# A change to a kernel

A Trainium2 kernel in raw Bass. Each change is traced through the code before it is run; then its result is given, and at the end why.

## The inputs

From the reference program:

~~~python
kernel_name = 'mk_seq_postln_d1_jaxref_r8_e421c1'
~~~

The reference program's inputs, by name, type and shape:

~~~text
L0_attn_x: float32 [4, 256, 512]
L0_attn_wq: float32 [512, 512]
L0_attn_wk: float32 [512, 512]
L0_attn_wv: float32 [512, 512]
L0_attn_wo: float32 [512, 512]
L0_ffn_w_gate: float32 [1376, 512]
L0_ffn_w_up: float32 [1376, 512]
L0_ffn_w_down: float32 [512, 1376]
~~~

## The kernel

This version passes the check below. Parts that the changes do not touch are left out, as marked.

~~~python
import concourse.bass as bass
from concourse import mybir
from contextlib import ExitStack
F32 = mybir.dt.float32
F32R = mybir.dt.float32r
BF16 = mybir.dt.bfloat16
ALU = mybir.AluOpType
ACT = mybir.ActivationFunctionType
P = 128
B, T, C, H, D = 4, 256, 512, 32, 16
INTER = 1376
NI = -(-INTER // P)
NT = T // P
NTT = B * NT
NC = C // P
SW = 3 * P
BIG = 1.0e30
HUGE = 3.0e38
SLOT = 8 * D
SROWS = 6 * D
QPAIR = 2
OCT = 8
PAIRS = H // QPAIR
OCTS = H // OCT
NP = B * PAIRS
NO = B * OCTS
NQ = NP // 2
MROWS = SROWS + 2 * OCT
Q_AT = (slice(0, 3), slice(3, 6, 2), slice(4, 5))
K_AT = (slice(2, 5), slice(1, 6, 4), slice(0, 1))
PIECE1, PIECE2 = 2, 5
QUARTER = 0.25
TO_HALVES = 2.0 ** 23 - 512
TO_WHOLES = 1024 - QUARTER
FROM_WHOLES = -(2.0 ** 23 + 512)
EPS = 1e-5
HALF = 512
NHALF = B * T // HALF
K_ID = 0
K_MASK = K_ID + P
K_ROT = K_MASK + 2 * P
K_HALF = K_ROT + 4 * NT
NK = K_HALF + 1
LAG_ST, LAG_PV, LAG_M = 7, 10, 5
STEPS = NP + LAG_PV - 1
R_PTS = 8
DENSE = [("proj", m, 0, (0, 1, 4, 5, 0, 1)[m], -1, 0) for m in range(6)] + [("proj", 4 + t, 1, t, -1, 0) for t in range(NT)]
TURN = []
for b in range(B):
    g = b * PAIRS
    if b:
        DENSE += [("outp", 1, b - 2, 1, g, 2)] if b > 1 else []
    if b + 1 < B:
        DENSE += [("proj", m, b + 1, m % 2, g + 1 + 2 * m, 2) for m in range(6 if b else 4)]
    else:
        DENSE += [("yt", 0, 0, 0, g, 1), ("yt", 1, 0, 1, g + 2, 1), ("yt", 2, 0, 0, g + 3, 1), ("yt", 3, 0, 1, g + 4, 1)]
        DENSE += [(kind, n, 0, int(kind == "up"), g + 5 + 3 * n + (kind == "up"), 2) for n in range(3) for kind in ("gate", "up")]
    if b:
        DENSE += [("outp", 0, b - 1, 0, g + 14, 2)]
        TURN += [(kind, n, b - 1, g + at) for kind, n, at in (("back", 0, 1), ("back", 1, 3), ("chan", 0, 5), ("back", 2, 9), ("back", 3, 11), ("chan", 1, 13))]
DENSE += [("outp", 1, B - 2, 1, NP, 2), ("yt", 4, 0, 0, NP + 4, 1), ("yt", 5, 0, 1, NP + 5, 1),
          ("outp", 0, B - 1, 0, STEPS, 0), ("outp", 1, B - 1, 1, STEPS, 0), ("yt", 6, 0, 0, STEPS, 0), ("yt", 7, 0, 1, STEPS, 0)]
TURN += [("back", 0, B - 1, NP + 1), ("back", 1, B - 1, NP + 3), ("chan", 0, B - 1, NP + 5),
         ("back", 2, B - 1, STEPS), ("back", 3, B - 1, STEPS), ("chan", 1, B - 1, STEPS)]
GU_STEPS = (3 * PAIRS - 1, 3 * PAIRS + 1, 3 * PAIRS + 5, 3 * PAIRS + 7)
EARLY = 3
def chunks(item):
    return NC if item[0] in ("proj", "outp", "gate", "up") else 1
def ended(g):
    return [i for i in DENSE if i[5] and i[4] + i[5] - 1 == g]
def turned(g):
    return [i for i in TURN if i[3] == g]
UNITS = [(0, c, 1) for c in range(NC)] + [(w, c, 2) for w in (1, 2, 3) for c in range(0, NC, 2)]
def layer(nc, xT, x, wqkvo, wgu, wd, consts, out):
    ctx = ExitStack()
    with ctx:
        def sb(name, shape, dt, where=ctx):
            return where.enter_context(nc.sbuf_tensor(name, shape, dt))
        K = sb("K", [P, NK], F32)
        ident = K[:, K_ID:K_ID + P]
        Y03 = sb("Y03", [P, 4 * C], F32)
        XH, XR, XL = [None] * 2, [None] * 2, [None] * 2
# ... lines 83 to 90 left out
        def y_tile(t):
            return (Y03, Y47)[t // 4][:, (t % 4) * C:(t % 4 + 1) * C]
        ph1 = ctx.enter_context(ExitStack())
        WQH = sb("WQH", [P, 3, NC, C], F32R, ph1)
        WQL = sb("WQL", [P, 3, NC, C], F32R, ph1)
        XH[0] = sb("XH0", [P, NC, T], F32R, ph1)
        with ExitStack() as phx:
            XR[0] = sb("XR0", [P, NC, T], F32, phx)
        XL[0] = sb("XL0", [P, NC, T], F32R, ph1)
        T1 = sb("T1", [P, C], F32, ph1)
        RQ = sb("RQ", [P, 4, C], F32, ph1)
        QS = sb("QS", [P, 2, NT, H // 2 * P], BF16, ph1)
        QT = [sb(f"QT{o}", [P, 2, OCT, T], BF16, ph1) for o in range(OCTS)]
        with ExitStack() as ph0:
            w_raw = sb("w_raw", [P, 4, NC, C], F32, ph0)
        PTS = sb("PTS", [P, R_PTS, SW], F32, ph1)
        OT = sb("OT", [P, H // 4, T], F32, ph1)
        ON = sb("ON", [P, NT, C], F32, ph1)
        OH = sb("OH", [P, NC, T], F32R, ph1)
        OL = sb("OL", [P, NC, T], F32R, ph1)
        V = sb("V", [P, 2, NT, H, 32], F32, ph1)
        WOH = sb("WOH", [P, NC, C], F32R, ph1)
        WOL = sb("WOL", [P, NC, C], F32R, ph1)
        RES = sb("RES", [P, NT, C], F32, ph1)
        MT = sb("MT", [P, 2, T], BF16, ph1)
        MP = sb("MP", [P, 2, NT, 2, OCT], BF16, ph1)
        nb = sb("nb", [P, 2, NT, OCT], F32, ph1)
        identb = sb("identb", [P, NT, P], BF16, ph1)
        maskb = sb("maskb", [P, NT, P], BF16, ph1)
        SM = sb("SM", [P, 2, SW], F32, ph1)
        rden = sb("rden", [P, 4, H // 2], F32, ph1)
        mv = sb("mv", [P, NT, 8], F32, ph1)
        st = sb("st", [P, NT, 6], F32, ph1)
        ph1.close()
        with ExitStack() as ph3:
            d_sb = sb("d_sb", [P, 2, C], F32, ph3)
# ... lines 127 to 132 left out
        NS = 4
        GH = sb("GH", [P, NS, 2 * NC * P], F32R)
        GL = sb("GL", [P, NS, 2 * NC * P], F32R)
        gu_raw = sb("gu_raw", [P, 2, 2 * NC * P], F32)
        YH = [sb("YH0", [P, NC, HALF], F32R)]
        YL = [sb("YL0", [P, NC, HALF], F32R)]
# ... lines 139 to 147 left out
        IQ = sb("IQ", [P, NI * B * T], F32R)
        DH = sb("DH", [P, NI, C], F32R)
        DL = sb("DL", [P, NI, C], F32R)
        bank = [ctx.enter_context(nc.psum_tensor(f"bank{i}", [P, 512], F32)) for i in range(4)]
        s_pair = ctx.enter_context(nc.psum_tensor("s_pair", [P, 2, 512], F32))
        st_pair = ctx.enter_context(nc.psum_tensor("st_pair", [P, 2, 512], F32))
        bank += [s_pair[:, 0, :], s_pair[:, 1, :], st_pair[:, 0, :], st_pair[:, 1, :]]
        bAV, bTR = bank[2], bank[3]
        bD, bG, bU = bank[2:4], bank[4:6], bank[6:8]
# ... lines 157 to 162 left out
        S = {n: ctx.enter_context(nc.semaphore("s_" + n)) for n in names}
        block = ctx.enter_context(nc.Block())
        def wait(eng, name, value):
            if not (isinstance(value, int) and value <= 0):
                eng.wait_ge(S[name], value)
        def slots(n, m, half, at):
            a, t = divmod(m, NT)
            return QS[:, a, t, :].rearrange("p (h k d) -> p h k d", k=8, d=D)[:, :, at, :]
        def rotated(m, half):
            heads = slice(half * (H // 2), (half + 1) * (H // 2))
            return RQ[:, m, :].rearrange("p (h o d) -> p h o d", o=1, d=D)[:, heads, :, :]
        @block.sync
        def _(sp):
            def load_xt(b):
                wait(sp, "proj", (b - 1) * 4)
                wait(sp, "vals", (b - 1) * NT)
                sp.dma_start(XR[b % 2][:, :, :], xT[b].rearrange("(c p) t -> p c t", p=P)).then_inc(S[f"xt_in{b % 2}"], 16)
            def load_xn(b):
                wait(sp, "y_out", b * NT)
                sp.dma_start(RES[:, :, :], x[b].rearrange("(t p) c -> p t c", p=P)).then_inc(S["xn_in"], 16)
            def stacks(k):
                b, o = divmod(k, OCTS)
                wait(sp, "stt", 4 * (k - OCTS) + 4)
                for a in range(2):
                    for t in range(NT):
                        sp.wait_ge(S["lo"], b * 8 + (o // 2) * 4 + a * NT + t + 1)
                        sp.dma_start_transpose(QT[o][:, a, :, t * P:(t + 1) * P],
                                               QS[:, a, t, (o % 2) * OCT * P:(o % 2 + 1) * OCT * P]).then_inc(S[f"stk{o}"], 16)
            def load_gu(i, slot):
                sp.wait_ge(S["vals"], NT * B)
                wait(sp, "gu_lo", i - 1)
                sp.dma_start(gu_raw[:, slot, :], wgu[bass.ds(i, 1)].rearrange("o p n -> p (o n)")).then_inc(S[f"gu_in{slot}"], 16)
            def load_wd(i, slot):
                wait(sp, "wd_lo", i - 1)
                sp.dma_start(wd_raw[:, slot, :], wd[bass.ds(i, 1)].rearrange("o p n -> p (o n)")).then_inc(S[f"wd_in{slot}"], 16)
# ... lines 198 to 243 left out
        def _(pool):
            for i in range(2):
                nc.gpsimd.memset(V[:, i, :, :, :], 0.0).then_inc(S["v_init"], 1)
                pool.wait_ge(S["v_init"], 2 * i + 1)
                nc.gpsimd.memset(V[:, i, :, :, D:D + 1], 1.0).then_inc(S["v_init"], 1)
            def split_gu(i, raw, slot):
                pool.wait_ge(S["gu_hi"], i + 1)
                nc.gpsimd.tensor_tensor(GL[:, slot, :], gu_raw[:, raw, :], GH[:, slot, :].bitcast(F32), ALU.subtract).then_inc(S["gu_lo"], 1)
            def split_wd(i, slot):
                pool.wait_ge(S["wd_hi"], i + 1)
                at = bass.ds(i, 1)
                nc.gpsimd.tensor_tensor(DL[:, at, :].rearrange("p o n -> p (o n)"), wd_raw[:, slot, :],
                                        DH[:, at, :].rearrange("p o n -> p (o n)").bitcast(F32), ALU.subtract).then_inc(S["wd_lo"], 1)
            def x_lo(n):
                pool.wait_ge(S["xh"], n)
                nc.gpsimd.tensor_tensor(XL[n % 2][:, :, :], XR[n % 2][:, :, :], XH[n % 2][:, :, :].bitcast(F32), ALU.subtract).then_inc(S["xl"], 1)
            def rest(n, half, m):
                pool.wait_ge(S["hi"], n * 8 + half * 4 + m + 1)
                nc.gpsimd.tensor_tensor(rotated(m, half), rotated(m, half), slots(n, m, half, slice(PIECE1, PIECE1 + 1)), ALU.subtract).then_inc(S["rest"], 1)
            def rstd(n, t):
                pool.wait_ge(S["ln_var"], n * NT + t + 1)
                nc.gpsimd.tensor_tensor(mv[:, t, 3:4], mv[:, t, 2:3], K[:, K_HALF:K_HALF + 1], ALU.pow).then_inc(S["ln_rstd"], 1)
            for m in range(4):
                rest(0, 0, m)
            for g in range(STEPS):
                b, s = divmod(g, PAIRS)
                if b < B:
                    for m in {1: [0], 2: [1, 2], 3: [3]}.get(s, []):
                        rest(b, 1, m)
                if b + 1 < B:
                    for m in {9: [0, 1], 10: [2], 11: [3]}.get(s, []):
                        rest(b + 1, 0, m)
                if b + 2 < B and s == 13:
                    x_lo(b + 2)
                if b > 1 and s in (0, 2):
                    rstd(b - 2, s // 2)
                if g in GU_STEPS:
                    i = GU_STEPS.index(g)
                    split_gu(i, i % 2, i)
# ... lines 283 to 301 left out
        def _(act):
            def w_hi(u):
                w, c, n = UNITS[u]
                act.wait_ge(S[f"w_in{u}"], 16)
                nc.scalar.activation(WQH[:, w, c:c + n, :] if w < 3 else WOH[:, c:c + n, :], w_raw[:, w, c:c + n, :], ACT.Copy).then_inc(S["w_hi"], 1)
            def x_hi_first(c):
                act.wait_ge(S[f"x_in{c}"], 16)
                nc.scalar.activation(XH[0][:, c, :], XR[0][:, c, :], ACT.Copy).then_inc(S["xh0"], 1)
            def x_hi(n):
                act.wait_ge(S[f"xt_in{n % 2}"], (n + 1) // 2 * 16)
                wait(act, "proj", (n - 1) * 4)
                wait(act, "vals", (n - 1) * NT)
                nc.scalar.activation(XH[n % 2][:, :, :], XR[n % 2][:, :, :], ACT.Copy).then_inc(S["xh"], 1)
            def sine(n, m, at):
                a, t = divmod(m, NT)
                act.wait_ge(S["proj"], n * 4 + m + 1)
                wait(act, "rope", n * 4 + m)
                sin = K[:, K_ROT + 4 * t + 2 * a + 1:K_ROT + 4 * t + 2 * a + 2]
                nc.scalar.activation(T1[:, :], bank[at][:, :], ACT.Copy, scale=sin).then_inc(S["t1"], 1)
            def values(n, t, at):
                act.wait_ge(S["vals"], n * NT + t + 1)
                wait(act, "pv", (n - 1) * (H // 4))
                act.wait_ge(S["v_init"], 4)
                nc.scalar.activation(V[:, n % 2, t, :, 0:D], bank[at][:, :].rearrange("p (h d) -> p h d", d=D), ACT.Copy).then_inc(S["v_sb"], 1)
            def first_piece(n, half, m):
                act.wait_ge(S["rope"], n * 4 + m + 1)
                for i in range(2):
                    wait(act, f"stk{i}" if half else f"stk{2 + i}", 64 * (n + half))
                at = (Q_AT, K_AT)[m // NT][0]
                nc.scalar.activation(slots(n, m, half, at), rotated(m, half).broadcast_to((P, H // 2, 3, D)), ACT.Copy).then_inc(S["hi"], 1)
            def second_piece(n, half, m):
                act.wait_ge(S["rest"], n * 8 + half * 4 + m + 1)
                at = (Q_AT, K_AT)[m // NT][1]
                nc.scalar.activation(slots(n, m, half, at), rotated(m, half).broadcast_to((P, H // 2, 2, D)), ACT.Copy).then_inc(S["mid"], 1)
            def max_out(g):
                act.wait_ge(S["mt_t"], g + 1)
                wait(act, f"mq{g % 2}", 16 * (g // 2))
                nc.scalar.activation(MT[0:2 * OCT, g % 2, :], bAV[0:2 * OCT, T:T + P].bitcast(BF16), ACT.Copy).then_inc(S["mt_c"], 1)
                act.wait_ge(S["mt_c"], g + 1)
                act.dma_start(QT[g % OCTS][SROWS:MROWS, 0, :, :],
                              MT[0:2 * OCT, g % 2, :].rearrange("p (o t) -> p o t", o=1).broadcast_to((2 * OCT, OCT, T))).then_inc(S[f"mq{g % 2}"], 16)
            def exps(p):
                act.wait_ge(S["stt"], p + 1)
                wait(act, "pv", (2 * p - R_PTS) // 4 + 1)
                u = 2 * p % R_PTS
                nc.scalar.activation(PTS[:, u:u + 2, :], st_pair[:, :, 0:SW], ACT.Exp, scale=-1.0).then_inc(S["pr"], 1)
            def pv_out(q):
                act.wait_ge(S["pv"], q + 1)
                n, g = divmod(q, H // 4)
                wait(act, "ob", n * 4 - (NT if g < H // 8 else 0))
                nc.scalar.activation(OT[:, g, :], bAV[:, 0:T], ACT.Copy).then_inc(S["ot"], 1)
            def chan_hi(n, k):
                act.wait_ge(S["oT"], n * 2 + k + 1)
                wait(act, "yp", n * NT)
                nc.scalar.activation(OH[:, 2 * k:2 * k + 2, :], bTR[:, :].rearrange("p (c t) -> p c t", c=2), ACT.Copy).then_inc(S["oh"], 1)
            def y_hi(t, at):
                half, r = divmod(t, NTT // NHALF)
                act.wait_ge(S["yt"], t + 1)
                nc.scalar.activation(YH[half][:, :, r * P:(r + 1) * P], bank[at][:, :].rearrange("p (c t) -> p c t", c=NC), ACT.Copy).then_inc(S["yh"], 1)
            def evacuate(item):
                kind, n, b, at = item[:4]
                if kind == "proj" and n < 4:
                    sine(b, n, at)
                elif kind == "proj":
                    values(b, n - 4, at)
                elif kind == "yt":
                    y_hi(n, at)
                elif kind == "gate":
                    act.wait_ge(S["g_mm"], n + 1)
                    act.wait_ge(S["lo"], 8 * B)
                    nc.scalar.activation(f_sil[:, n, :], bank[at][:, :], ACT.Copy).then_inc(S["gu_out"], 1)
                elif kind == "up":
                    act.wait_ge(S["u_mm"], n + 1)
                    for i in range(OCTS):
                        act.wait_ge(S[f"stk{i}"], 64 * B)
                    nc.scalar.activation(f_v[:, n, :], bank[at][:, :], ACT.Copy).then_inc(S["gu_out"], 1)
            def split_gu(i, raw, slot, used):
                act.wait_ge(S[f"gu_in{raw}"], (i - raw) * 8 + 16)
                wait(act, "u_mm", used)
                nc.scalar.activation(GH[:, slot, :], gu_raw[:, raw, :], ACT.Copy).then_inc(S["gu_hi"], 1)
            def split_wd(i, slot):
                act.wait_ge(S[f"wd_in{slot}"], (i - slot) * 8 + 16)
                nc.scalar.activation(DH[:, bass.ds(i, 1), :].rearrange("p o n -> p (o n)"), wd_raw[:, slot, :], ACT.Copy).then_inc(S["wd_hi"], 1)
            for c in range(NC):
                act.dma_start(w_raw[:, 0, c, :], wqkvo[0, c * P:(c + 1) * P]).then_inc(S[f"w_in{c}"], 16)
# ... lines 387 to 389 left out
            w_hi(4)
            w_hi(5)
            act.wait_ge(S["k_in"], 16)
            for name, dst, at in (("ident", identb, K_ID), ("mask", maskb, K_MASK + P)):
                twice = K[:, at:at + P].rearrange("p (o k) -> p o k", o=1).broadcast_to((P, NT, P))
                nc.scalar.activation(dst[:, :, :], twice, ACT.Copy).then_inc(S[name], 1)
            for m in range(4):
                sine(0, m, DENSE[m][3])
                if m == 0:
                    w_hi(6)
                    w_hi(7)
                first_piece(0, 0, m)
                if m == 1:
                    x_hi(1)
                if m:
                    second_piece(0, 0, m - 1)
            second_piece(0, 0, 3)
            for t in range(NT):
                values(0, t, t)
            w_hi(8)
            w_hi(9)
            for t in range(NT):
                values(1, t, t)
            for g in range(STEPS):
                b, s = divmod(g, PAIRS)
                if LAG_M <= g <= NP + 1 and (g - LAG_M) % 4 == 0:
                    max_out((g - LAG_M) // 4)
                if LAG_ST <= g < NP + LAG_ST:
                    exps(g - LAG_ST)
                if g >= LAG_PV and g % 2 == 0:
                    pv_out((g - LAG_PV) // 2)
                if b < B:
                    for m in {1: [0], 2: [1, 2], 3: [3]}.get(s, []):
                        first_piece(b, 1, m)
                        if m:
                            second_piece(b, 1, m - 1)
                    if s == 3:
                        second_piece(b, 1, 3)
                if b + 1 < B:
                    for m in {9: [0, 1], 10: [2], 11: [3]}.get(s, []):
                        first_piece(b + 1, 0, m)
                        if m:
                            second_piece(b + 1, 0, m - 1)
                    if s == 11:
                        second_piece(b + 1, 0, 3)
                if b + 2 < B and s == 12:
                    x_hi(b + 2)
                for item in turned(g):
                    if item[0] == "chan":
                        chan_hi(item[2], item[1])
                for item in ended(g):
                    evacuate(item)
                if g in GU_STEPS:
                    i = GU_STEPS.index(g)
                    split_gu(i, i % 2, i, 0)
            def silu(n, slot):
                src = f_sil[:, slot, :] if isinstance(n, int) and n < EARLY else bG[slot][:, :]
                act.wait_ge(S["g_mm"], n + 1)
                if isinstance(n, int) and n < EARLY:
                    act.wait_ge(S["gu_out"], 2 * n + 1)
                elif isinstance(n, int) and n < 4:
                    act.wait_ge(S["uv"], n - 1)
                nc.scalar.activation(f_sil[:, slot, :], src, ACT.Silu, scale=1.0 / 128).then_inc(S["sil"], 1)
            def magnitude_and_sign(n):
                act.wait_ge(S["f_clip"], n + 1)
                nc.scalar.activation(f_a[:, :], f_c[:, :], ACT.Abs).then_inc(S["f_abs"], 1)
                nc.scalar.activation(f_s[:, :], f_c[:, :], ACT.Sign).then_inc(S["f_sgn"], 1)
            silu(0, 0)
            silu(1, 1)
            chan_hi(B - 1, 1)
            silu(2, 2)
            magnitude_and_sign(0)
            silu(3, 1)
            for item in DENSE[-2:]:
                evacuate(item)
            magnitude_and_sign(1)
            act.wait_ge(S["y_out"], NTT)
            magnitude_and_sign(2)
            split_wd(0, 0)
# ... lines 469 to 490 left out
            for t in range(NTT):
                r = t % 2
                act.wait_ge(S["dn"], t + 1)
                if t >= 2:
                    act.wait_ge(S["o_clip"], t - 1)
                nc.scalar.activation(d_sb[:, r, :], bD[r][:, :], ACT.Copy, scale=128.0).then_inc(S["d_out"], 1)
                act.wait_ge(S["o_clip"], t + 1)
                nc.scalar.activation(d_a[:, r, :], d_c[:, r, :], ACT.Abs).then_inc(S["o_abs"], 1)
                nc.scalar.activation(d_s[:, r, :], d_c[:, r, :], ACT.Sign).then_inc(S["o_sgn"], 1)
        @block.vector
        def _(dve):
            def w_lo(u):
                w, c, n = UNITS[u]
                dve.wait_ge(S["w_hi"], u + 1)
                c = slice(c, c + n)
                hi, lo = (WQH[:, w, c, :], WQL[:, w, c, :]) if w < 3 else (WOH[:, c, :], WOL[:, c, :])
                nc.vector.tensor_tensor(lo, w_raw[:, w, c, :], hi.bitcast(F32), ALU.subtract).then_inc(S["w_lo"], 1)
            def rotate(n, m, at):
                a, t = divmod(m, NT)
                dve.wait_ge(S["t1"], n * 4 + m + 1)
                wait(dve, "lo", (n - 1) * 8 + 4 + m + 1)
                cos = K[:, K_ROT + 4 * t + 2 * a:K_ROT + 4 * t + 2 * a + 1]
                src = bank[at][:, :].rearrange("p (h e d) -> p h e d", e=2, d=D // 2)
                sn = T1[:, :].rearrange("p (h e d) -> p h e d", e=2, d=D // 2)
                dst = RQ[:, m, :].rearrange("p (h e d) -> p h e d", e=2, d=D // 2)
                nc.vector.scalar_tensor_tensor(out=dst[:, :, 0, :], in0=src[:, :, 0, :], scalar=cos, in1=sn[:, :, 1, :],
                                               op0=ALU.mult, op1=ALU.subtract)
                nc.vector.scalar_tensor_tensor(out=dst[:, :, 1, :], in0=src[:, :, 1, :], scalar=cos, in1=sn[:, :, 0, :],
                                               op0=ALU.mult, op1=ALU.add).then_inc(S["rope"], 1)
            def third_piece(n, half, m):
                dve.wait_ge(S["mid"], n * 8 + half * 4 + m + 1)
                at = (Q_AT, K_AT)[m // NT][2]
                nc.vector.tensor_tensor(slots(n, m, half, at), rotated(m, half), slots(n, m, half, slice(PIECE2, PIECE2 + 1)), ALU.subtract).then_inc(S["lo"], 1)
            def maximum(p):
                dve.wait_ge(S["sc"], p + 1)
                g, u = divmod(2 * p, OCT)
                if u == 0:
                    wait(dve, "mp", g - 1)
                for half in range(2):
                    for t, cols in ((0, slice(0, P)), (1, slice(P, SW))):
                        above = K[:, K_MASK + P:K_MASK + 2 * P] if t == 0 else K[:, K_MASK:K_MASK + 2 * P]
                        last = nc.vector.tensor_tensor_reduce(out=SM[:, half, cols], in0=s_pair[:, half, cols], in1=above, scale=1.0, scalar=HUGE,
                                                              op0=ALU.add, op1=ALU.min, accum_out=nb[:, g % 2, t, u + half:u + half + 1])
                last.then_inc(S["mx"], 1)
            def max_pieces(g):
                dve.wait_ge(S["mx"], 4 * g + 4)
                wait(dve, "mt_t", g - 1)
                r = g % 2
                nc.vector.tensor_scalar(MP[:, r, :, 0, :], nb[:, r, :, :], -1.0, None, ALU.mult).then_inc(S["mp0"], 1)
                dve.wait_ge(S["mp0"], g + 1)
                nc.vector.scalar_tensor_tensor(out=MP[:, r, :, 1, :], in0=nb[:, r, :, :], scalar=-1.0, in1=MP[:, r, :, 0, :],
                                               op0=ALU.mult, op1=ALU.subtract).then_inc(S["mp"], 1)
            def normalise(n, u):
                half, t = divmod(u, NT)
                dve.wait_ge(S["ob"], n * 4 + u + 1)
                src = bTR[:, :].rearrange("p (h d) -> p h d", d=32)
                r = rden[:, u, :].rearrange("p (h o) -> p h o", o=1)
                nc.vector.reciprocal(r, src[:, :, D:D + 1]).then_inc(S["rd"], 1)
                wait(dve, "oT", n * 2)
                dve.wait_ge(S["rd"], n * 4 + u + 1)
                nc.vector.tensor_tensor(ON[:, t, half * (C // 2):(half + 1) * (C // 2)].rearrange("p (h d) -> p h d", d=D),
                                        src[:, :, 0:D], r.broadcast_to((P, H // 2, D)), ALU.mult).then_inc(S["on"], 1)
            def chan_lo(n, k):
                dve.wait_ge(S["oh"], n * 2 + k + 1)
                nc.vector.tensor_tensor(OL[:, 2 * k:2 * k + 2, :], bTR[:, :].rearrange("p (c t) -> p c t", c=2),
                                        OH[:, 2 * k:2 * k + 2, :].bitcast(F32), ALU.subtract).then_inc(S["ol"], 1)
            def residual(n, t, at):
                dve.wait_ge(S["xn_in"], n * 16 + 16)
                dve.wait_ge(S["yp"], n * NT + t + 1)
                nc.vector.tensor_tensor(RES[:, t, :], bank[at][:, :], RES[:, t, :], ALU.add).then_inc(S["res"], 1)
                dve.wait_ge(S["res"], n * NT + t + 1)
                nc.vector.bn_stats(st[:, t, :], RES[:, t, :]).then_inc(S["ln_dve"], 1)
                dve.wait_ge(S["ln_dve"], n * 2 * NT + 2 * t + 1)
                nc.vector.bn_aggr(mv[:, t, 0:2], st[:, t, :]).then_inc(S["ln_dve"], 1)
                dve.wait_ge(S["ln_dve"], n * 2 * NT + 2 * t + 2)
                nc.vector.tensor_scalar(mv[:, t, 2:3], mv[:, t, 1:2], EPS, None, ALU.add).then_inc(S["ln_var"], 1)
            def layernorm(n, t):
                dve.wait_ge(S["ln_rstd"], n * NT + t + 1)
                nc.vector.tensor_scalar(y_tile(n * NT + t), RES[:, t, :], mv[:, t, 0:1], mv[:, t, 3:4],
                                        ALU.subtract, ALU.mult).then_inc(S["y_out"], 1)
            def y_lo(t, at):
                half, r = divmod(t, NTT // NHALF)
                dve.wait_ge(S["yh"], t + 1)
                nc.vector.tensor_tensor(YL[half][:, :, r * P:(r + 1) * P], bank[at][:, :].rearrange("p (c t) -> p c t", c=NC),
                                        YH[half][:, :, r * P:(r + 1) * P].bitcast(F32), ALU.subtract).then_inc(S["yl"], 1)
            def use(item):
                kind, n, b, at = item[:4]
                if kind == "proj" and n < 4:
                    rotate(b, n, at)
                elif kind == "back":
                    normalise(b, n)
                elif kind == "chan":
                    chan_lo(b, n)
                elif kind == "outp":
                    residual(b, n, at)
                elif kind == "yt":
                    y_lo(n, at)
            strips = QS[:, :, :, :].rearrange("p a t (h k) -> p (a t) h k", k=P)
            nc.vector.memset(strips[:, :, :, SROWS:P], 0.0).then_inc(S["pads"], 1)
            dve.wait_ge(S["pads"], 1)
            own = QS[:, 1, :, :].rearrange("p t (o h k) -> p t o h k", h=OCT, k=P)
            for h in range(OCT):
                last = nc.vector.memset(own[:, :, :, h, SROWS + h:SROWS + h + OCT + 1:OCT], 1.0)
            last.then_inc(S["pads"], 1)
            for c in range(NC):
                dve.wait_ge(S["xh0"], c + 1)
                nc.vector.tensor_tensor(XL[0][:, c, :], XR[0][:, c, :], XH[0][:, c, :].bitcast(F32), ALU.subtract).then_inc(S["xl0"], 1)
                w_lo(c)
            w_lo(4)
            w_lo(5)
            dve.wait_ge(S["k_in"], 16)
            for m in range(4):
                rotate(0, m, DENSE[m][3])
                if m == 0:
                    w_lo(6)
                    w_lo(7)
                if m == 1:
                    dve.wait_ge(S["xh"], 1)
                    nc.vector.tensor_tensor(XL[1][:, :, :], XR[1][:, :, :], XH[1][:, :, :].bitcast(F32), ALU.subtract).then_inc(S["xl1"], 1)
                if m:
                    third_piece(0, 0, m - 1)
            third_piece(0, 0, 3)
            w_lo(8)
            w_lo(9)
            for g in range(STEPS):
                b, s = divmod(g, PAIRS)
                if g < NP:
                    maximum(g)
                    if g % 4 == 3:
                        max_pieces(g // 4)
                if b < B:
                    for m in {3: [0, 1], 4: [2, 3]}.get(s, []):
                        third_piece(b, 1, m)
                if b + 1 < B:
                    for m in {11: [0, 1], 12: [2, 3]}.get(s, []):
                        third_piece(b + 1, 0, m)
                if b > 1 and s in (1, 3):
                    layernorm(b - 2, s // 2)
                for item in turned(g - 1):
                    use(item)
                for item in ended(g - 1):
                    use(item)
            def silu_up(n, slot, v):
                early = isinstance(n, int) and n < EARLY
                dve.wait_ge(S["sil"], n + 1)
                dve.wait_ge(S["gu_out" if early else "u_mm"], 2 * n + 2 if early else n + 1)
                nc.vector.tensor_tensor(f_v[:, v, :], f_sil[:, slot, :], f_v[:, v, :] if early else bU[slot][:, :], ALU.mult).then_inc(S["uv"], 1)
            def whole(src, halves, wholes, sem, count):
                nc.vector.tensor_scalar(halves, src, -QUARTER, TO_HALVES, ALU.add, ALU.add).then_inc(S[sem], 1)
                dve.wait_ge(S[sem], count + 1)
                nc.vector.tensor_scalar(wholes, halves, TO_WHOLES, FROM_WHOLES, ALU.add, ALU.add).then_inc(S[sem], 1)
                dve.wait_ge(S[sem], count + 2)
            def truncate(n, at, v):
                dve.wait_ge(S["uv"], n + 1)
                nc.vector.tensor_scalar(f_c[:, :], f_v[:, v, :], -128.0, 127.0, ALU.max, ALU.min).then_inc(S["f_clip"], 1)
                dve.wait_ge(S["f_abs"], n + 1)
                whole(f_a[:, :], f_n[:, 0, :], f_n[:, 1, :], "f_whole", n * 2)
                dve.wait_ge(S["f_sgn"], n + 1)
                nc.vector.tensor_tensor(IQ[:, bass.ds(at, HALF)], f_n[:, 1, :], f_s[:, :], ALU.mult).then_inc(S["iq"], 1)
            normalise(B - 1, 2)
            silu_up(0, 0, 0)
            normalise(B - 1, 3)
            silu_up(1, 1, 1)
            chan_lo(B - 1, 1)
            silu_up(2, 2, 2)
            truncate(0, 0, 0)
            residual(B - 1, 0, 0)
            residual(B - 1, 1, 1)
            for t in range(NT):
                layernorm(B - 1, t)
            for item in DENSE[-2:]:
                use(item)
            truncate(1, B * T, 1)
            silu_up(3, 1, 3)
            truncate(2, 2 * B * T, 2)
# ... lines 666 to 677 left out
            def clip(t):
                dve.wait_ge(S["d_out"], t + 1)
                nc.vector.tensor_scalar(d_c[:, t % 2, :], d_sb[:, t % 2, :], -128.0, 127.0, ALU.max, ALU.min).then_inc(S["o_clip"], 1)
            def second_layernorm(t):
                r = t % 2
                dve.wait_ge(S["z_rstd"], t + 1)
                if t >= 2:
                    dve.wait_ge(S[f"stored{r}"], 16 * (t // 2))
                nc.vector.tensor_scalar(o[:, r, :], z[:, r, :], mz[:, r, 0:1], mz[:, r, 3:4], ALU.subtract, ALU.mult).then_inc(S["z_out"], 1)
            for t in range(NTT):
                r = t % 2
# ... lines 689 to 705 left out
        def _(pe):
            def product(dst, c, ah, al, bh, bl):
                nc.tensor.matmul(dst, ah, bh, start=(c == 0), stop=False)
                nc.tensor.matmul(dst, ah, bl, start=False, stop=False)
                return nc.tensor.matmul(dst, al, bh, start=False, stop=(c == NC - 1))
            def wait_read(item):
                name, n, b = item[:3]
                sem, count = {"proj": ("rope", 4 * b + n + 1) if n < 4 else ("v_sb", NT * b + n - 3), "outp": ("res", NT * b + n + 1),
                              "yt": ("yl", n + 1), "gate": ("gu_out", 2 * n + 1), "up": ("gu_out", 2 * n + 2),
                              "back": ("on", 4 * b + n + 1), "chan": ("ol", 2 * b + n + 1)}[name]
                pe.wait_ge(S[sem], count)
            def bank_free(item):
                before = [i for i in DENSE[:DENSE.index(item)] if i[3] == item[3]]
                if before:
                    wait_read(before[-1])
            def turn_free(item):
                if TURN.index(item):
                    wait_read(TURN[TURN.index(item) - 1])
            def weights_by_y(dst, slot, k, c, half):
                wh, wl = (m[:, slot, :].rearrange("p (k c n) -> p k c n", k=2, c=NC) for m in (GH, GL))
                return product(dst[:, :], c, wh[:, k, c, :], wl[:, k, c, :], YH[half][:, c, :], YL[half][:, c, :])
            def dense(item, c):
                what, n, m, at = item[:4]
                dst = bank[at]
                if c == 0:
                    bank_free(item)
                if what == "proj":
                    w, t = divmod(n, NT)
                    if m == 0:
                        pe.wait_ge(S["xl0"], c + 1)
                    elif c == 0 and m == 1:
                        pe.wait_ge(S["xl1"], 1)
                    elif c == 0:
                        pe.wait_ge(S["xl"], m - 1)
                    pe.wait_ge(S["w_lo"], c + 1 if w == 0 else NC + 2 * (w - 1) + c // 2 + 1)
                    tok = slice(t * P, (t + 1) * P)
                    last = product(dst[:, :], c, XH[m % 2][:, c, tok], XL[m % 2][:, c, tok], WQH[:, w, c, :], WQL[:, w, c, :])
                    done = "proj" if w < 2 else "vals"
                elif what == "outp":
                    if c == 0:
                        pe.wait_ge(S["w_lo"], NC + 6)
                        pe.wait_ge(S["ol"], m * 2 + 2)
                    tok = slice(n * P, (n + 1) * P)
                    last = product(dst[:, :], c, OH[:, c, tok], OL[:, c, tok], WOH[:, c, :], WOL[:, c, :])
                    done = "yp"
                elif what in ("gate", "up"):
                    if c == 0:
                        pe.wait_ge(S["gu_lo"], n + 1)
                        pe.wait_ge(S["yl"], NTT // 2)
                    last = weights_by_y(dst, n, what == "up", c, 0)
                    done = "g_mm" if what == "gate" else "u_mm"
                else:
                    pe.wait_ge(S["y_out"], n + 1)
                    for i in range(NC):
                        last = nc.tensor.transpose(dst[:, i * P:(i + 1) * P], y_tile(n)[:, i * P:(i + 1) * P], ident)
                    done = "yt"
                if c == chunks(item) - 1:
                    last.then_inc(S[done], 1)
            def turn(item):
                what, n, m, _ = item
                turn_free(item)
                if what == "back":
                    half, t = divmod(n, NT)
                    groups = H // 8
                    pe.wait_ge(S["ot"], m * 2 * groups + (half + 1) * groups)
                    for g in range(groups):
                        last = nc.tensor.transpose(bTR[:, g * P:(g + 1) * P], OT[:, half * groups + g, t * P:(t + 1) * P], ident)
                    last.then_inc(S["ob"], 1)
                else:
                    pe.wait_ge(S["on"], m * 4 + 2 * (n + 1))
                    for i in range(2):
                        for t in range(NT):
                            last = nc.tensor.transpose(bTR[:, i * T + t * P:i * T + (t + 1) * P],
                                                       ON[:, t, (2 * n + i) * P:(2 * n + i + 1) * P], ident)
                    last.then_inc(S["oT"], 1)
            def maxima(g):
                pe.wait_ge(S["mp"], g + 1)
                wait(pe, "ot", (4 * g + LAG_M - 1 - LAG_PV) // 2 + 1)
                for t in range(NT):
                    last = nc.tensor.transpose(bAV[0:2 * OCT, T + t * P // 2:T + (t + 1) * P // 2].bitcast(BF16),
                                               MP[:, g % 2, t, :, :].rearrange("p k h -> p (k h)"), identb[:, 0, :])
                last.then_inc(S["mt_t"], 1)
            def scores(p):
                b, j = divmod(p, PAIRS)
                o = j // 4
                if j % 4 == 0:
                    pe.wait_ge(S[f"stk{o}"], 64 * (b + 1))
                wait(pe, "mx", p)
                for half in range(2):
                    q = QT[o][0:SROWS, 0, (2 * j + half) % OCT, :]
# ... lines 796 to 798 left out
                    last = nc.tensor.matmul(to[:, P:SW], q[:, P:T], k[:, 0:T], start=True, stop=True)
                last.then_inc(S["sc"], 1)
            def shifted(p):
                b, j = divmod(p, PAIRS)
                g = p // 4
                if p % 4 == 0:
                    pe.wait_ge(S[f"mq{g % 2}"], 16 * (g // 2 + 1))
                wait(pe, "pr", p)
                for half in range(2):
                    q = QT[g % OCTS][0:MROWS, 0, (2 * j + half) % OCT, :]
# ... lines 809 to 829 left out
            def gate(n, i, slot, half, bank):
                pe.wait_ge(S["gu_lo"], i + 1)
                if not (isinstance(n, int) and n < 4):
                    pe.wait_ge(S["sil"], n - 1)
                for c in range(NC):
                    last = weights_by_y(bG[bank], slot, 0, c, half)
                last.then_inc(S["g_mm"], 1)
            def up(n, slot, half, bank):
                if not (isinstance(n, int) and n < 4):
                    pe.wait_ge(S["uv"], n - 1)
                for c in range(NC):
                    last = weights_by_y(bU[bank], slot, 1, c, half)
                last.then_inc(S["u_mm"], 1)
# ... lines 843 to 854 left out
            for at in (2, 3):
                wait_read(DENSE[at])
            for g in range(STEPS):
                if g < NP:
# ... lines 859 to 868 left out
                        for c in range(chunks(item) * k // n, chunks(item) * (k + 1) // n):
                            dense(item, c)
                for item in turned(g):
                    turn(item)
                if g == NP + 2:
                    pe.wait_ge(S["mx"], NP)
                    gate(3, 3, 3, 0, 1)
            pe.wait_ge(S["pr"], NP)
            turn(TURN[-3])
            for c in range(NC):
                if c == 2:
                    turn(TURN[-2])
                last = weights_by_y(bU[1], 3, 1, c, 0)
            last.then_inc(S["u_mm"], 1)
            turn(TURN[-1])
            for item in DENSE[-4:]:
                for c in range(chunks(item)):
                    dense(item, c)
            pe.wait_ge(S["yl"], NTT)
            for n in range(NS, 2 * NS):
                gate(n, n - NS, n - NS, 1, n % 2)
                up(n, n - NS, 1, n % 2)
            with pe.Fori(NS, NI - 1, 2) as i:
                for u in range(2):
                    for half in range(NHALF):
# ... lines 894 to 898 left out
            for t in range(NTT):
                wait(pe, "d_out", t - 1)
                for i in range(NI):
                    if t == 0 and i == 0:
# ... lines 903 to 911 left out
                    last = nc.tensor.matmul(bD[t % 2][:, :], a, DL[:, i, :], start=False, stop=(i == NI - 1))
                last.then_inc(S["dn"], 1)
def kernel(**inputs):
    import numpy as np
    import concourse.bacc as bacc
    from concourse.bass_utils import run_bass_kernel_spmd
    def pairs_apart(w):
        return w.reshape(H, D // 2, 2, C).transpose(0, 2, 1, 3).reshape(C, C)
    def padded(w):
        return np.concatenate([w, np.zeros((NI * P - INTER, C), w.dtype)])
# ... lines 922 to 937 left out
    for name, v in (("xT", xs.transpose(0, 2, 1)), ("x", xs), ("wqkvo", wqkvo), ("wgu", gu), ("wd", wd), ("consts", k)):
        v = np.ascontiguousarray(v)
        arrays[name] = v
        args.append(nc.dram_tensor(name, v.shape, mybir.dt.from_np(v.dtype), kind="ExternalInput").ap())
    args.append(nc.dram_tensor("out", (B * T, C), F32, kind="ExternalOutput").ap())
# ... lines 943 to 946 left out
~~~

## The check

Each version is built for the chip and then run in the instruction-level simulator with its race detector on. The run must end, and the outputs must be finite and agree with the reference within bounds. A version can fail by a data race, a semaphore race, a deadlock, NaN or inf, wrong values, a read of memory that it has not written, or a refusal by the build. The simulator fills memory that was never written with NaN and refuses most reads of bytes that still belong to an earlier tile.

## Change 1, to the kernel above

~~~diff
--- before.py
+++ after.py
@@ -44,7 +44,7 @@
 LAG_ST, LAG_PV, LAG_M = 7, 10, 5
 STEPS = NP + LAG_PV - 1
 R_PTS = 8
-DENSE = [("proj", m, 0, (0, 1, 4, 5, 0, 1)[m], -1, 0) for m in range(6)] + [("proj", 4 + t, 1, t, -1, 0) for t in range(NT)]
+DENSE = [("proj", m, 0, (0, 1, 4, 5, 0, 1)[m], -1, 0) for m in range(6)] + [("proj", 4 + t, 1, 2 + t, -1, 0) for t in range(NT)]
 TURN = []
 for b in range(B):
     g = b * PAIRS
@@ -53,8 +53,8 @@
     if b + 1 < B:
         DENSE += [("proj", m, b + 1, m % 2, g + 1 + 2 * m, 2) for m in range(6 if b else 4)]
     else:
-        DENSE += [("yt", 0, 0, 0, g, 1), ("yt", 1, 0, 1, g + 2, 1), ("yt", 2, 0, 0, g + 3, 1), ("yt", 3, 0, 1, g + 4, 1)]
-        DENSE += [(kind, n, 0, int(kind == "up"), g + 5 + 3 * n + (kind == "up"), 2) for n in range(3) for kind in ("gate", "up")]
+        DENSE += [("yt", 0, 0, 0, g, 1), ("yt", 1, 0, 1, g + 2, 1), ("yt", 2, 0, 0, g + 3, 1), ("yt", 3, 0, 1, g + 5, 1)]
+        DENSE += [("gate", 0, 0, 0, g + 7, 2), ("up", 0, 0, 1, g + 9, 2), ("gate", 1, 0, 0, g + 11, 2), ("up", 1, 0, 1, g + 12, 2)]
     if b:
         DENSE += [("outp", 0, b - 1, 0, g + 14, 2)]
         TURN += [(kind, n, b - 1, g + at) for kind, n, at in (("back", 0, 1), ("back", 1, 3), ("chan", 0, 5), ("back", 2, 9), ("back", 3, 11), ("chan", 1, 13))]
@@ -62,8 +62,8 @@
           ("outp", 0, B - 1, 0, STEPS, 0), ("outp", 1, B - 1, 1, STEPS, 0), ("yt", 6, 0, 0, STEPS, 0), ("yt", 7, 0, 1, STEPS, 0)]
 TURN += [("back", 0, B - 1, NP + 1), ("back", 1, B - 1, NP + 3), ("chan", 0, B - 1, NP + 5),
          ("back", 2, B - 1, STEPS), ("back", 3, B - 1, STEPS), ("chan", 1, B - 1, STEPS)]
-GU_STEPS = (3 * PAIRS - 1, 3 * PAIRS + 1, 3 * PAIRS + 5, 3 * PAIRS + 7)
-EARLY = 3
+GU_STEPS = (3 * PAIRS - 1, 3 * PAIRS + 1, 3 * PAIRS + 8, 3 * PAIRS + 12)
+EARLY = 2
 def chunks(item):
     return NC if item[0] in ("proj", "outp", "gate", "up") else 1
 def ended(g):
@@ -97,7 +97,7 @@
         with ExitStack() as phx:
             XR[0] = sb("XR0", [P, NC, T], F32, phx)
         XL[0] = sb("XL0", [P, NC, T], F32R, ph1)
-        T1 = sb("T1", [P, C], F32, ph1)
+        T1 = sb("T1", [P, 2, C], F32, ph1)
         RQ = sb("RQ", [P, 4, C], F32, ph1)
         QS = sb("QS", [P, 2, NT, H // 2 * P], BF16, ph1)
         QT = [sb(f"QT{o}", [P, 2, OCT, T], BF16, ph1) for o in range(OCTS)]
@@ -117,7 +117,7 @@
         nb = sb("nb", [P, 2, NT, OCT], F32, ph1)
         identb = sb("identb", [P, NT, P], BF16, ph1)
         maskb = sb("maskb", [P, NT, P], BF16, ph1)
-        SM = sb("SM", [P, 2, SW], F32, ph1)
+        SM = sb("SM", [P, 2, SW], BF16, ph1)
         rden = sb("rden", [P, 4, H // 2], F32, ph1)
         mv = sb("mv", [P, NT, 8], F32, ph1)
         st = sb("st", [P, NT, 6], F32, ph1)
@@ -268,12 +268,12 @@
             for g in range(STEPS):
                 b, s = divmod(g, PAIRS)
                 if b < B:
-                    for m in {1: [0], 2: [1, 2], 3: [3]}.get(s, []):
+                    for m in {1: [0], 2: [1], 3: [2], 4: [3]}.get(s, []):
                         rest(b, 1, m)
                 if b + 1 < B:
-                    for m in {9: [0, 1], 10: [2], 11: [3]}.get(s, []):
+                    for m in {9: [0], 10: [1], 11: [2], 12: [3]}.get(s, []):
                         rest(b + 1, 0, m)
-                if b + 2 < B and s == 13:
+                if b + 2 < B and s == 14:
                     x_lo(b + 2)
                 if b > 1 and s in (0, 2):
                     rstd(b - 2, s // 2)
@@ -315,9 +315,9 @@
             def sine(n, m, at):
                 a, t = divmod(m, NT)
                 act.wait_ge(S["proj"], n * 4 + m + 1)
-                wait(act, "rope", n * 4 + m)
+                wait(act, "rope", n * 4 + m - 1)
                 sin = K[:, K_ROT + 4 * t + 2 * a + 1:K_ROT + 4 * t + 2 * a + 2]
-                nc.scalar.activation(T1[:, :], bank[at][:, :], ACT.Copy, scale=sin).then_inc(S["t1"], 1)
+                nc.scalar.activation(T1[:, m % 2, :], bank[at][:, :], ACT.Copy, scale=sin).then_inc(S["t1"], 1)
             def values(n, t, at):
                 act.wait_ge(S["vals"], n * NT + t + 1)
                 wait(act, "pv", (n - 1) * (H // 4))
@@ -393,23 +393,27 @@
             for name, dst, at in (("ident", identb, K_ID), ("mask", maskb, K_MASK + P)):
                 twice = K[:, at:at + P].rearrange("p (o k) -> p o k", o=1).broadcast_to((P, NT, P))
                 nc.scalar.activation(dst[:, :, :], twice, ACT.Copy).then_inc(S[name], 1)
-            for m in range(4):
-                sine(0, m, DENSE[m][3])
-                if m == 0:
-                    w_hi(6)
-                    w_hi(7)
-                first_piece(0, 0, m)
-                if m == 1:
-                    x_hi(1)
-                if m:
-                    second_piece(0, 0, m - 1)
+            sine(0, 0, DENSE[0][3])
+            w_hi(6)
+            first_piece(0, 0, 0)
+            sine(0, 1, DENSE[1][3])
+            w_hi(7)
+            x_hi(1)
+            first_piece(0, 0, 1)
+            second_piece(0, 0, 0)
+            sine(0, 2, DENSE[2][3])
+            sine(0, 3, DENSE[3][3])
+            second_piece(0, 0, 1)
+            first_piece(0, 0, 2)
+            first_piece(0, 0, 3)
+            second_piece(0, 0, 2)
             second_piece(0, 0, 3)
             for t in range(NT):
                 values(0, t, t)
             w_hi(8)
             w_hi(9)
             for t in range(NT):
-                values(1, t, t)
+                values(1, t, 2 + t)
             for g in range(STEPS):
                 b, s = divmod(g, PAIRS)
                 if LAG_M <= g <= NP + 1 and (g - LAG_M) % 4 == 0:
@@ -419,20 +423,20 @@
                 if g >= LAG_PV and g % 2 == 0:
                     pv_out((g - LAG_PV) // 2)
                 if b < B:
-                    for m in {1: [0], 2: [1, 2], 3: [3]}.get(s, []):
+                    for m in {1: [0], 2: [1], 3: [2], 4: [3]}.get(s, []):
                         first_piece(b, 1, m)
                         if m:
                             second_piece(b, 1, m - 1)
-                    if s == 3:
+                    if s == 4:
                         second_piece(b, 1, 3)
                 if b + 1 < B:
-                    for m in {9: [0, 1], 10: [2], 11: [3]}.get(s, []):
+                    for m in {9: [0], 10: [1], 11: [2], 12: [3]}.get(s, []):
                         first_piece(b + 1, 0, m)
                         if m:
                             second_piece(b + 1, 0, m - 1)
-                    if s == 11:
+                    if s == 12:
                         second_piece(b + 1, 0, 3)
-                if b + 2 < B and s == 12:
+                if b + 2 < B and s == 13:
                     x_hi(b + 2)
                 for item in turned(g):
                     if item[0] == "chan":
@@ -457,8 +461,8 @@
             silu(0, 0)
             silu(1, 1)
             chan_hi(B - 1, 1)
-            silu(2, 2)
             magnitude_and_sign(0)
+            silu(2, 0)
             silu(3, 1)
             for item in DENSE[-2:]:
                 evacuate(item)
@@ -511,7 +515,7 @@
                 wait(dve, "lo", (n - 1) * 8 + 4 + m + 1)
                 cos = K[:, K_ROT + 4 * t + 2 * a:K_ROT + 4 * t + 2 * a + 1]
                 src = bank[at][:, :].rearrange("p (h e d) -> p h e d", e=2, d=D // 2)
-                sn = T1[:, :].rearrange("p (h e d) -> p h e d", e=2, d=D // 2)
+                sn = T1[:, m % 2, :].rearrange("p (h e d) -> p h e d", e=2, d=D // 2)
                 dst = RQ[:, m, :].rearrange("p (h e d) -> p h e d", e=2, d=D // 2)
                 nc.vector.scalar_tensor_tensor(out=dst[:, :, 0, :], in0=src[:, :, 0, :], scalar=cos, in1=sn[:, :, 1, :],
                                                op0=ALU.mult, op1=ALU.subtract)
@@ -599,17 +603,17 @@
             w_lo(4)
             w_lo(5)
             dve.wait_ge(S["k_in"], 16)
-            for m in range(4):
-                rotate(0, m, DENSE[m][3])
-                if m == 0:
-                    w_lo(6)
-                    w_lo(7)
-                if m == 1:
-                    dve.wait_ge(S["xh"], 1)
-                    nc.vector.tensor_tensor(XL[1][:, :, :], XR[1][:, :, :], XH[1][:, :, :].bitcast(F32), ALU.subtract).then_inc(S["xl1"], 1)
-                if m:
-                    third_piece(0, 0, m - 1)
-            third_piece(0, 0, 3)
+            rotate(0, 0, DENSE[0][3])
+            w_lo(6)
+            rotate(0, 1, DENSE[1][3])
+            w_lo(7)
+            dve.wait_ge(S["xh"], 1)
+            nc.vector.tensor_tensor(XL[1][:, :, :], XR[1][:, :, :], XH[1][:, :, :].bitcast(F32), ALU.subtract).then_inc(S["xl1"], 1)
+            third_piece(0, 0, 0)
+            rotate(0, 2, DENSE[2][3])
+            rotate(0, 3, DENSE[3][3])
+            for m in range(1, 4):
+                third_piece(0, 0, m)
             w_lo(8)
             w_lo(9)
             for g in range(STEPS):
@@ -619,10 +623,10 @@
                     if g % 4 == 3:
                         max_pieces(g // 4)
                 if b < B:
-                    for m in {3: [0, 1], 4: [2, 3]}.get(s, []):
+                    for m in {3: [0], 4: [1], 5: [2, 3]}.get(s, []):
                         third_piece(b, 1, m)
                 if b + 1 < B:
-                    for m in {11: [0, 1], 12: [2, 3]}.get(s, []):
+                    for m in {11: [0], 12: [1], 13: [2, 3]}.get(s, []):
                         third_piece(b + 1, 0, m)
                 if b > 1 and s in (1, 3):
                     layernorm(b - 2, s // 2)
@@ -652,10 +656,10 @@
             normalise(B - 1, 3)
             silu_up(1, 1, 1)
             chan_lo(B - 1, 1)
-            silu_up(2, 2, 2)
             truncate(0, 0, 0)
             residual(B - 1, 0, 0)
             residual(B - 1, 1, 1)
+            silu_up(2, 0, 2)
             for t in range(NT):
                 layernorm(B - 1, t)
             for item in DENSE[-2:]:
@@ -724,6 +728,10 @@
             def weights_by_y(dst, slot, k, c, half):
                 wh, wl = (m[:, slot, :].rearrange("p (k c n) -> p k c n", k=2, c=NC) for m in (GH, GL))
                 return product(dst[:, :], c, wh[:, k, c, :], wl[:, k, c, :], YH[half][:, c, :], YL[half][:, c, :])
+            def strips(dst, slot, k, which):
+                for c in which:
+                    last = weights_by_y(dst, slot, k, c, 0)
+                return last
             def dense(item, c):
                 what, n, m, at = item[:4]
                 dst = bank[at]
@@ -780,6 +788,8 @@
                     last.then_inc(S["oT"], 1)
             def maxima(g):
                 pe.wait_ge(S["mp"], g + 1)
+                if g == 0:
+                    pe.wait_ge(S["v_sb"], 2 * NT)
                 wait(pe, "ot", (4 * g + LAG_M - 1 - LAG_PV) // 2 + 1)
                 for t in range(NT):
                     last = nc.tensor.transpose(bAV[0:2 * OCT, T + t * P // 2:T + (t + 1) * P // 2].bitcast(BF16),
@@ -872,18 +882,24 @@
                     turn(item)
                 if g == NP + 2:
                     pe.wait_ge(S["mx"], NP)
-                    gate(3, 3, 3, 0, 1)
+                    gate(2, 2, 2, 0, 0)
+                if g == NP + LAG_ST:
+                    pe.wait_ge(S["gu_lo"], 4)
+                    strips(bG[1], 3, 0, (0, 1))
+            strips(bG[1], 3, 0, (2, 3)).then_inc(S["g_mm"], 1)
+            turn(TURN[-3])
             pe.wait_ge(S["pr"], NP)
-            turn(TURN[-3])
-            for c in range(NC):
-                if c == 2:
-                    turn(TURN[-2])
-                last = weights_by_y(bU[1], 3, 1, c, 0)
-            last.then_inc(S["u_mm"], 1)
+            strips(bU[0], 2, 1, (0, 1))
+            turn(TURN[-2])
+            strips(bU[0], 2, 1, (2, 3)).then_inc(S["u_mm"], 1)
             turn(TURN[-1])
-            for item in DENSE[-4:]:
+            strips(bU[1], 3, 1, (0, 1))
+            for item in DENSE[-4:-2]:
                 for c in range(chunks(item)):
                     dense(item, c)
+            strips(bU[1], 3, 1, (2, 3)).then_inc(S["u_mm"], 1)
+            for item in DENSE[-2:]:
+                dense(item, 0)
             pe.wait_ge(S["yl"], NTT)
             for n in range(NS, 2 * NS):
                 gate(n, n - NS, n - NS, 1, n % 2)
~~~

### Trace

1. Hunks in order.
 - `DENSE`: batch 1's two value projections move from banks 0, 1 to 2, 3. `yt` 3 moves to 53. Gate/up 0 and 1 sit at 55, 57, 59, 60, and item 2 leaves the list.
 - `GU_STEPS` becomes (47, 49, 56, 60) and `EARLY` 2.
 - `T1` gets two slots; `SM` becomes BF16.
 - Pool, ACT and DVE piece schedules spread by one step; `x_hi`/`x_lo` move one step later.
 - `sine` waits one `rope` less and, like `rotate`, uses `T1[:, m % 2, :]`.
 - ACT and DVE prologues are reordered; `values(1, t, 2 + t)`.
 - `silu(2, 0)` follows `magnitude_and_sign(0)`; `silu_up(2, 0, 2)` follows the residuals.
 - PE: new `strips`, a `v_sb` wait in `maxima(0)`, and a new tail with gate 2 in `bG[0]` and gate 3 split in two.

2. Banks 2 and 3 are `bAV` and `bTR`. Does anything overwrite batch 1's values before ACT reads them? The first printed later writer is `maxima(0)`, which now waits `v_sb >= 2 * NT` = 4; ACT increments `v_sb` in `values(0,0)`, `(0,1)`, `(1,0)`, `(1,1)`, so 4 covers both reads. `turn` and the later uses of `bAV` follow on PE. Those `values` precede ACT's loop, so the wait cannot form a cycle. For banks 0 and 1, `bank_free` of `proj` 0, 1 of batch 1 now finds `proj` 4, 5 of batch 0: `v_sb` 1 and 2. The prologue that issues these items (843 to 854) is left out.

3. `T1`. `sine(n, m)` overwrites the slot read by rotation number n*4+m-2, counted from 0; that one is finished when `rope` is n*4+m-1. The wait names this value. First trips: m = 0, 1 need none, m = 2 waits 1, m = 3 waits 2. Across a batch, m = 0 of n = 1 waits 3, rotation (0,2), slot 0. Four per batch keeps the parity.

4. Prologue cycle? ACT: sine0, w_hi6, first0, sine1, w_hi7, x_hi1, first1, second0, sine2, sine3, second1, first2, first3, second2, second3. DVE: rotate0, w_lo6, rotate1, w_lo7, XL1, third0, rotate2, rotate3, third1..3. first1 needs `rope` 2, which rotate1 gives after w_lo6. third0 needs `mid` 1, issued by ACT before sine2. second1 needs `rest` 2, hence `hi` 2, from first1. first2 needs `rope` 3, after third0. Every wait points backwards. `hi`, `mid` and `lo` still rise in order of m, so the counts keep their meaning. Value weights need `w_lo` 8, reached before XL1.

5. Loop schedule. ACT's second pieces run at steps 2, 3, 4, 4; DVE's thirds at 3, 4, 5, 5. For the other half ACT has 10, 11, 12, 12 and DVE 11, 12, 13, 13. `rotate(b+1, m)` waits `lo` b*8+4+m+1: m = 0 runs at DVE step 3, after third0 in the same body; m = 1 at step 5, after step 4's third; m = 2, 3 at 7, 9. Scores of octet 2 at step 8 need thirds of step 5; the next batch at step 16 needs those of 13. `x_lo` at 14 precedes the projection at 17. None of these closes a cycle. SP's middle lines are left out.

6. Early gates. yt 3 on PE at 53, `y_hi` at ACT 53, `y_lo` at DVE 54; gate 0 at 55 waits `yl` 4. Ends are 56, 58, 60, 61, so `gu_out` is gate0, up0, gate1, up1, matching 2n+1 and 2n+2. `outp` at 62 waits `gu_out` 3 on bank 0; bank 1 at 64 waits 4. `lo` 32 comes at DVE step 53, before ACT's 56. The final stacks need `stt` 48, from step 54, before ACT's 58.

7. Gate 2 in bank 4 at step 66: is `s_pair` still being read? `pe.wait_ge(S["mx"], NP)` closes it, covering bank 5 for gate 3 too. It needs `gu_lo` 3, from ACT and Pool step 56. Gate 3 begins at step 71; `STEPS` is 73, so that step exists, and `gu_lo` 4 comes from step 60. Its start flag is only on c = 0, and nothing printed writes bank 5 between the halves. The Trainium skill's PSUM page says a start clears bits only in its own bank and quadrants, so transposes elsewhere leave the partial sum alone. `bU[0]` and `bU[1]` follow `pr >= NP`, so `st_pair` has been read.

8. Tail counts. `g_mm` 3 is gate 2 and 4 gate 3; `u_mm` 3 and 4 likewise. `silu(2, 0)` overwrites `f_sil` slot 0 after `uv` 1, when `silu_up(0)` has read it; `silu(3, 1)` waits `uv` 2. `silu_up(2)` is no longer early and waits `u_mm` 3. `gate(4)` into `bG[0]` waits `sil` 3, `up(4)` into `bU[0]` waits `uv` 3: both name the new readers.

9. Tail cycle? `turn(TURN[-3])` needs `ot` 32, from ACT step 72. `turn(TURN[-1])` needs normalise 2 and 3; DVE's silu_up 0 between them and silu_up 1 after them wait only for ACT (`sil` 1, 2 and `gu_out` 2, 4). ACT then does chan_hi, magnitude 0 (`f_clip` from truncate 0), silu 2, silu 3. PE's `outp` needs `ol` 8, before truncate 0. residual, then silu_up 2 (`u_mm` 3 already given), then layernorm release the last `yt`. No loop appears. Later `silu(4)` follows `magnitude_and_sign(2)`, which follows silu_up 3, so slot reuse holds.

10. `SM` in BF16: nothing printed reads it; the minimum goes to `nb`, still F32. Could rounding reach the answer? Even a coarser `nb` only changes a softmax shift, which cancels, and 1e30 fits bf16. The output is SBUF, so the PSUM write-width rule does not apply. A builder objection to a BF16 elementwise result with F32 accumulation is not settled by the printed lines.

11. Space and overlays. `T1` adds 2048 bytes, `SM` frees 1536, net 512; the total cannot be formed. `GH` to `YL0` take 57344 bytes, ending exactly where `T1` starts, so they are unaffected. `w_raw` (32768) is still matched by `PTS`..`OL` (12288+8192+3*4096+...; precisely 12288+8192+4096+4096+4096 = 32768). Later buffers see `RQ`, `QS`, `QT` shifted by 2048. The `lo` and `stk` waits cover all of `RQ` and `QS`; truncation's writes follow `ob`, hence all attention matmuls. Lines 139 to 147 are left out.

12. No printed access lacks an ordering. The riskiest new access is `maxima(0)` writing `bAV`, closed by the new `v_sb` wait; the unseen overlay buffers and the BF16 `SM` leave some doubt. The forecast is a pass.

Verdict before the run: it passes the check (chance of passing: 84 in 100).

### Result

The version passed the check. It also gave the right result on a Trainium2 chip.

## Why change 1 passed

A near version failed with a data race:

~~~text
RaceCondition: Single-core race (core 0)
WRITE(SM) without proper synchronization with prior op WRITE(SM) which is DVE instruction #37, but this WRITE is only synchronized with DVE instructions through #34.
Prior Instruction I-1492 : DVE TENSOR_TENSOR_REDUCE_ADD_MIN wait:S[s_sc]>=1 out=[dt.float32@SM_set:[[384, 128], [1, 128]], dt.float32@nb_set:[[32, 128], [1, 1]]] in=[dt.float32@s_pair_set:[[1024, 128], [1, 128]], dt.float32@K_set+256:[[393, 128], [1, 128]], 300000000000000000000000000000000000000, 1] isa_opcode=174 verify=True op_name=TENSOR_TENSOR_REDUCE_ADD_MIN rd1_en=True subdim=0 shape=CustomDveShape.TTSS imm2=0.0 row=1 perf_max=0 stateful=False 
[cut]
~~~

From that version to this one:

~~~diff
--- before.py
+++ after.py
@@ -118,5 +118,5 @@
         identb = sb("identb", [P, NT, P], BF16, ph1)
         maskb = sb("maskb", [P, NT, P], BF16, ph1)
-        SM = sb("SM", [P, SW], F32, ph1)
+        SM = sb("SM", [P, 2, SW], BF16, ph1)
         rden = sb("rden", [P, 4, H // 2], F32, ph1)
         mv = sb("mv", [P, NT, 8], F32, ph1)
@@ -534,5 +534,5 @@
                     for t, cols in ((0, slice(0, P)), (1, slice(P, SW))):
                         above = K[:, K_MASK + P:K_MASK + 2 * P] if t == 0 else K[:, K_MASK:K_MASK + 2 * P]
-                        last = nc.vector.tensor_tensor_reduce(out=SM[:, cols], in0=s_pair[:, half, cols], in1=above, scale=1.0, scalar=HUGE,
+                        last = nc.vector.tensor_tensor_reduce(out=SM[:, half, cols], in0=s_pair[:, half, cols], in1=above, scale=1.0, scalar=HUGE,
                                                               op0=ALU.add, op1=ALU.min, accum_out=nb[:, g % 2, t, u + half:u + half + 1])
                 last.then_inc(S["mx"], 1)
~~~

The near version breaks at `SM`, a scratch output written four times per `maximum(p)` with no wait between the writes. In this version `out=SM[:, half, cols]` over `[P, 2, SW]` gives four disjoint destinations: half 0 and half 1, each with columns 0 to 127 and 128 to 383.

Successive calls are ordered: `last.then_inc(S["mx"], 1)`, then PE's `wait(pe, "mx", p)` in `scores`, then `dve.wait_ge(S["sc"], p + 1)`.

The near version had `SM[:, cols]` over `[P, SW]`, so half 1 rewrote half 0's columns inside one call. The message names a write of `SM` against DVE instruction #37 (I-1492, `wait:S[s_sc]>=1`, 128 columns), synchronized only through #34. The later writer is cut from the message; it is likely half 1, t = 0 of `maximum(0)`. The deciding rule is the message's: DVE program order alone does not order two writes of the same bytes.

The half axis also stood in the kernel before the change; the change only narrows `SM` to BF16, and the `min` results still go to F32 `nb`. The shared banks hold through `pe.wait_ge(S["v_sb"], 2 * NT)`, and `T1` through two slots with `wait(act, "rope", n * 4 + m - 1)`.

The trace in hindsight. Steps 2, 3, 7 and 8 carried the forecast: `v_sb` 4 before `maxima(0)`, `rope` n*4+m-1 for the two `T1` slots, `mx` 64 before bank 4, and `sil` 3 and `uv` 3 for the fifth gate and up; these recount correctly. Step 10 judged only the dtype and readers of `SM`, so the write-after-write inside `maximum` was never examined, and step 12's "No printed access lacks an ordering" was wider than its checks. Step 11's claim about where `GH` to `YL0` sit rests partly on left-out lines, as do step 2's prologue and step 5's stack loads. The result settles the builder's acceptance of BF16 `SM` with F32 `nb`.

To carry over. When a scratch output nobody reads is reshaped or retyped, check that unsynchronized writes on the same engine still have disjoint destinations within one call, and that a semaphore chain or an explicit drain separates successive calls that write the same bytes.
